# A change to a kernel

A Trainium2 kernel in raw Bass. Each change is traced through the code before it is run; then its result is given, and at the end why.

## The inputs

From the reference program:

~~~python
kernel_name = 'mk_xattn_ffn_d1_seqx_r4_2f1d88'
~~~

The reference program's inputs, by name, type and shape:

~~~text
x: float32 [32, 128, 256]
ctx_1024: float32 [32, 128, 256]
L0_xattn_w_proj: float32 [256, 256]
L0_xattn_b_proj: float32 [256]
L0_ffn_Wr: float32 [8, 256]
L0_ffn_br: float32 [8]
L0_ffn_W1: float32 [8, 1024, 256]
L0_ffn_b1: float32 [8, 1024]
L0_ffn_W2: float32 [8, 256, 1024]
L0_ffn_b2: float32 [8, 256]
~~~

## The kernel

This version passes the check below. Parts that the changes do not touch are left out, as marked.

~~~python
from contextlib import ExitStack
import concourse.bass as bass
from concourse import mybir
P = 128
D = 256
H = 16
DH = D // H
PAIRS = H // 2
NB = 32
TOK = NB * P
E = 8
F = 1024
KC = D // P
FC = F // P
TILES = TOK // P + E - 1
REGION = TOK + P
SPARE = E * REGION
ROW = D + 16
NOWHERE = 1.0e6
SCALE = 1.0 / DH ** 0.5
EPS = 1e-5
F32 = mybir.dt.float32
F32R = mybir.dt.float32r
BF16 = mybir.dt.bfloat16
I32 = mybir.dt.int32
U32 = mybir.dt.uint32
ALU = mybir.AluOpType
ACT = mybir.ActivationFunctionType
# ... lines 29 to 35 stand in the diff
    CONST_WIDTH += _n
RING = (("p2", 1), ("p3", 1), ("p0", 0), ("p1", 0), ("q_a", -1), ("q_b", -1), ("n", 3), ("o", 1))
UNROLL = 4
FIRST_A, LAST_A = -5, NB + 4
LOOP_A = (2, 7)
FIRST_F, LAST_F = -3, TILES + 1
LOOP_F = (1, 9)
def uses_before(step):
    return sum(1 for s in range(FIRST_A, step) for _, lag in RING if 0 <= s - lag < NB)
STEADY = uses_before(UNROLL * LOOP_A[0]) - len(RING) * UNROLL * LOOP_A[0]
class Step:
    def __init__(self, round_, place, count):
        self.round, self.place, self.count = round_, place, count
        self.fixed = isinstance(round_, int)
        self.number = UNROLL * round_ + place
    def has(self, lag, least=0):
        return not self.fixed or least <= self.number - lag < self.count
    def item(self, lag):
        return self.number - lag
    def side(self, lag, n=2):
        return (self.place - lag) % n
    def turn(self, lag, n=2):
        return UNROLL // n * self.round + (self.place - lag) // n
# ... lines 59 to 68 left out
def walk(engine, first, last, loop, count, body):
    for s in range(first, UNROLL * loop[0]):
        body(Step(s // UNROLL, s % UNROLL, count))
    with engine.Fori(loop[0], loop[1]) as round_:
        for place in range(UNROLL):
            body(Step(round_, place, count))
    for s in range(UNROLL * loop[1], last + 1):
        body(Step(s // UNROLL, s % UNROLL, count))
# ... lines 77 to 88 left out
def build(nc, x, ctx_rows, ctx_heads, w_proj_t, b_proj, wr_t, b_r, experts, b1_cols, b2, consts, out):
# ... lines 90 to 92 left out
    with ExitStack() as ctx:
        def sb(name, shape, dt, where=None):
            return (where or ctx).enter_context(nc.sbuf_tensor(name, shape, dt))
        def sem(name):
            return ctx.enter_context(nc.semaphore(name))
        def sems(name):
            return [sem(f"{name}{i}") for i in range(2)]
        psum_s = [ctx.enter_context(nc.psum_tensor(f"scores{h}", [P, PAIRS, P], F32)) for h in range(2)]
        psum_r = [ctx.enter_context(nc.psum_tensor(f"transfer{i}", [P, 512], F32)) for i in range(2)]
        psum_m = [ctx.enter_context(nc.psum_tensor(f"sums{i}", [P, 512], F32)) for i in range(2)]
        cst = sb("cst", [P, CONST_WIDTH], F32)
        def const(name):
            a, b = CONST_COLS[name]
# ... lines 106 to 115 stand in the diff
        b1_sb = sb("b1_sb", [P, E, FC], F32)
        w_sb = sb("w_sb", [P, 4 * E, F], F32)
        taken = sb("taken", [P, E], BF16)
        pad = sb("pad", [P, ROW], F32)
        consts_in = sem("consts_in")
        consts_set = sem("consts_set")
        experts_in = sem("experts_in")
        spare_written = sem("spare_written")
        x_in, row_out = ([sem(f"{n}{i}") for i in range(4)] for n in ("x_in", "row_out"))
        k_in, v_in, xr_in = sems("k_in"), sems("v_in"), sems("xr_in")
        stats1, root1, shift1, norm1 = sem("stats1"), sem("root1"), sem("shift1"), sem("norm1")
        q_lo = sem("q_lo")
        k_neg, k_split, k_ready = sem("k_neg"), sem("k_split"), sem("k_ready")
        scores_done = sems("scores_done")
# ... lines 130 to 136 stand in the diff
        choice, hot_done = sem("choice"), sem("hot_done")
        rank_done, taken_done, place, place_done = sem("rank_done"), sem("taken_done"), sem("place"), sem("place_done")
# ... lines 139 to 147 stand in the diff
            b_r_sb = sb("b_r_sb", [P, E], F32, a)
            x_sb = [sb(f"x_sb{i}", [P, D], F32, a) for i in range(4)]
            xn = sb("xn", [P, D], F32, a)
            q_parts = [sb(f"q_parts{i}", [P, H, 2, 2, DH], F32, a) for i in range(2)]
            q_t = sb("q_t", [P, PAIRS, P], F32R, a)
            k_raw = [sb(f"k_raw{i}", [P, PAIRS, P], F32, a) for i in range(2)]
            k_parts = [sb(f"k_parts{i}", [P, PAIRS, P], F32R, a) for i in range(2)]
            k_t = sb("k_t", [P, PAIRS, 2, P], F32R, a)
            shifted = [sb(f"shifted{i}", [P, PAIRS, P], F32, a) for i in range(2)]
# ... lines 157 to 162 stand in the diff
            x2n = sb("x2n", [P, D], F32, a)
            x2n_t = sb("x2n_t", [P, KC, P], F32, a)
            st1, st2 = sb("st1", [P, 6], F32, a), sb("st2", [P, 6], F32, a)
            mv1, mv2 = ([sb(f"mv{n}{i}", [P, 2], F32, a) for i in range(2)] for n in (1, 2))
            ve1, ve2 = ([sb(f"ve{n}{i}", [P, 1], F32, a) for i in range(2)] for n in (1, 2))
            rs1, rs2 = ([sb(f"rs{n}{i}", [P, 1], F32, a) for i in range(2)] for n in (1, 2))
            nm1, nm2 = ([sb(f"nm{n}{i}", [P, 1], F32, a) for i in range(2)] for n in (1, 2))
            smax = sb("smax", [P, H], F32, a)
            recip = sb("recip", [P, H], F32, a)
            logits = sb("logits", [P, E], F32, a)
            top = sb("top", [P, E], F32, a)
            top_at = sb("top_at", [P, E], U32, a)
            top_f = sb("top_f", [P, 1], F32, a)
            hot = [sb(f"hot{i}", [P, E], BF16, a) for i in range(2)]
            spot_x = sb("spot_x", [P, E], F32, a)
            spot_f = sb("spot_f", [P, 1], F32, a)
            spot_i = [sb(f"spot_i{i}", [P, 1], U32, a) for i in range(4)]
            block = a.enter_context(nc.Block())
            @block.sync
            def _(sp):
                sp.dma_start(cst[:, :], consts).then_inc(consts_in, 16)
                def step(s):
                    if s.has(-1, 1):
                        sp.wait_ge(scores_done[1], s.item(-1))
                    elif s.has(-1):
                        sp.wait_ge(consts_set, CONSTS_SET)
                    elif s.has(0):
                        sp.wait_ge(pv_done, s.item(0) - 1)
                    if s.has(0):
                        p = s.side(0)
                        sp.dma_start(v_one[p][:, :, :].rearrange("p h e -> p (h e)"), ctx_rows[bass.ds(s.item(0) * P, P), :]).then_inc(v_in[p], 16)
# ... lines 194 to 198 left out
                    if s.has(-5):
# ... lines 200 to 202 left out
                        sp.dma_start(x_sb[p][:, :], x_rows[bass.ds(s.item(-5) * P, P), :]).then_inc(x_in[p], 16)
                    if s.has(1):
                        p = s.side(1)
                        if s.has(1, 2):
                            sp.wait_ge(x2_done, s.item(1) - 1)
                        sp.dma_start(xr_sb[p][:, :], x_rows[bass.ds(s.item(1) * P, P), :]).then_inc(xr_in[p], 16)
# ... lines 209 to 221 left out
            def _(pool):
                pool.memset(pad[:, :], 0.0).then_inc(number_set, 1)
                for p in range(4):
                    pool.memset(row[p][:, D:ROW], 0.0).then_inc(number_set, 1)
                pool.wait_ge(consts_in, CONSTS_IN)
                pool.wait_ge(number_set, 5)
                pool.memset(pad[:, D:D + 1], NOWHERE).then_inc(consts_set, 1)
                for p in range(4):
                    pool.tensor_scalar(row[p][:, D:D + 1], const("lane"), float((p - UNROLL) * P), None, ALU.add).then_inc(number_set, 1)
                def step(s):
                    if s.has(3):
                        p = s.side(3)
                        pool.wait_ge(stats2, CHAIN * (s.item(3) + 1))
                        if s.has(3, 2):
                            pool.wait_ge(norm2, s.item(3) - 1)
                        pool.tensor_tensor(rs2[p][:, :], ve2[p][:, :], const("power"), ALU.pow).then_inc(root2, 1)
                    if s.has(-3):
                        q = s.side(-3)
                        pool.wait_ge(stats1, CHAIN * (s.item(-3) + 1))
                        if s.has(-3, 2):
                            pool.wait_ge(norm1, s.item(-3) - 1)
                        pool.tensor_tensor(rs1[q][:, :], ve1[q][:, :], const("power"), ALU.pow).then_inc(root1, 1)
# ... lines 244 to 247 left out
                    if s.has(3):
                        r = s.side(3, 4)
                        if s.has(3, 4):
                            pool.wait_ge(row_out[r], 16 * s.turn(3, 4))
                        else:
                            pool.wait_ge(number_set, 6 + r)
                        pool.tensor_tensor(row[r][:, D:D + 1], row[r][:, D:D + 1], const("round"), ALU.add).then_inc(number_set, 1)
                        pool.tensor_scalar(nm2[p][:, :], mv2[p][:, 0:1], rs2[p][:, 0:1], -1.0, ALU.mult, ALU.mult).then_inc(shift2, 1)
                    if s.has(-3):
                        pool.tensor_scalar(nm1[q][:, :], mv1[q][:, 0:1], rs1[q][:, 0:1], -1.0, ALU.mult, ALU.mult).then_inc(shift1, 1)
                    if s.has(-2):
                        p = s.side(-2)
                        pool.wait_ge(k_neg, s.item(-2) + 1)
                        pool.tensor_tensor(k_parts[p][:, :, :], k_raw[p][:, :, :], k_parts[p][:, :, :].bitcast(F32), ALU.add
# ... lines 262 to 265 left out
                        x_heads = xn[:, :].rearrange("p (h d) -> p h d", h=H)
                        pool.tensor_tensor(lo[0], x_heads, hi[0], ALU.subtract).then_inc(q_lo, 1)
                    if s.has(5):
                        pool.wait_ge(number_set, NUMBERS + s.item(5) + 1)
                        pool.wait_ge(place_done, s.item(5) + 1)
                    if s.has(-2):
                        pool.tensor_tensor(lo[1], x_heads, hi[1], ALU.subtract).then_inc(q_lo, 1)
                    if s.has(5):
                        r = s.side(5, 4)
                        pool.indirect_dma_start(
                            out=routed, out_offset=bass.IndirectOffsetOnAxis(ap=spot_i[r][:, 0:1], axis=0),
                            in_=row[r][:, :], in_offset=None).then_inc(row_out[r], 16)
                walk(pool, FIRST_A, LAST_A, LOOP_A, NB, step)
                for p in range(4):
                    pool.wait_ge(row_out[p], 16 * (NB // 4))
                pool.wait_ge(spare_written, 16)
            @block.scalar
            def _(act):
                act.dma_start(b_proj_sb[:, :], spread(b_proj, 0, P)).then_inc(consts_in, 16)
                act.dma_start(w_proj_sb[:, :, :], w_proj_t.rearrange("(c p) n -> p c n", p=P)).then_inc(consts_in, 16)
                act.dma_start(wr_sb[:, :, :], wr_t.rearrange("(c p) n -> p c n", p=P)).then_inc(consts_in, 16)
                act.dma_start(b_r_sb[:, :], spread(b_r, 0, P)).then_inc(consts_in, 16)
                act.dma_start(b1_sb[:, :, :], b1_cols).then_inc(consts_in, 16)
                act.wait_ge(consts_set, CONSTS_SET)
# ... lines 290 to 297 left out
                def step(s):
                    if s.has(1):
                        if s.has(1, 1):
                            act.wait_ge(pv_done, s.item(1))
                        for n in range(2, 4):
                            read_ring(s, f"p{n}", p_t[:, 4 * n:4 * n + 4, :], ACT.Exp, scale=SCALE)
                    if s.has(3):
                        p, r = s.side(3), s.side(3, 4)
                        act.wait_ge(shift2, s.item(3) + 1)
                        if s.has(3, 1):
                            act.wait_ge(ring_full, s.ring("n", 1) + 1)
                        act.activation(x2n[:, :], row[r][:, 0:D], ACT.Identity, bias=nm2[p][:, 0:1], scale=rs2[p][:, 0:1]).then_inc(norm2, 1)
                    if s.has(-2):
# ... lines 311 to 313 left out
                            act.wait_ge(ring_full, s.ring("q_b", 1) + 1)
                        act.activation(q_parts[p][:, :, :, 0, :].bitcast(F32R),
                                       spread(x_sb[r][:, :].rearrange("p (h d) -> p h d", h=H), 2, 2),
                                       ACT.Identity, bias=nm1[p][:, 0:1], scale=rs1[p][:, 0:1])
                        if s.has(-2, 1):
                            act.wait_ge(q_lo, 2 * s.item(-2))
                        act.activation(xn[:, :], x_sb[r][:, :], ACT.Identity, bias=nm1[p][:, 0:1], scale=rs1[p][:, 0:1]).then_inc(norm1, 1)
                    if s.has(-3):
                        p = s.side(-3)
                        act.wait_ge(k_in[p], 32 * (s.turn(-3) + 1))
# ... lines 324 to 332 stand in the diff
                        if s.has(-1, 1):
                            act.wait_ge(scores_done[1], s.item(-1))
                        for n, name in enumerate(("q_a", "q_b")):
                            read_ring(s, name, q_t[:, 4 * n:4 * n + 4, :], ACT.Copy)
                    if s.has(3):
                        if s.has(3, 1):
                            act.wait_ge(logits_done, s.item(3))
                        read_ring(s, "n", x2n_t[:, :, :], ACT.Copy)
                    if s.has(1):
                        if s.has(1, 1):
                            act.wait_ge(proj_done, s.item(1))
                        read_ring(s, "o", o_t[:, :, :], ACT.Copy)
                walk(act, FIRST_A, LAST_A, LOOP_A, NB, step)
            @block.tensor
            def _(pe):
                pe.wait_ge(consts_in, CONSTS_IN)
                pe.wait_ge(consts_set, CONSTS_SET)
                def transposes(s, name, parts):
                    n = s.ring(name)
                    if not s.fixed or n >= 2:
                        pe.wait_ge(ring_read, n - 1)
                    for c, part in enumerate(parts):
                        last = pe.transpose(psum_r[s.bank(name)][:, P * c:P * c + P], part, ident)
                    last.then_inc(ring_full, 1)
                def scores(s, half):
                    if s.has(-1, 1):
                        pe.wait_ge(shifted_done[half], s.item(-1))
                    for j in range(PAIRS // 2):
                        pair = PAIRS // 2 * half + j
                        last = pe.matmul(psum_s[half][:, 2 * j:2 * j + 2, :], q_t[:, pair, :], k_t[:, pair, :, :],
# ... lines 363 to 369 stand in the diff
                            transposes(s, f"p{n}", [shifted[1][:, 4 * n - 8 + j, :] for j in range(4)])
                    if s.has(2):
                        pe.wait_ge(o_done, s.item(2) + 1)
                    if s.has(5):
                        b = s.item(5)
# ... lines 375 to 393 stand in the diff
                        last.then_inc(proj_done, 1)
                    if s.has(1):
# ... lines 396 to 413 stand in the diff
                        transposes(s, "q_a", [parts[:, j, :] for j in range(4)])
                        transposes(s, "q_b", [parts[:, j, :] for j in range(4, 8)])
# ... lines 416 to 442 stand in the diff
                dve.tensor_tensor(rest, b_proj_sb[:, :], b_proj_parts[:, :], ALU.subtract).then_inc(split, 1)
                dve.tensor_scalar(kept, b_proj_parts[:, :], const("part0"), None, ALU.mult).then_inc(split, 1)
                dve.wait_ge(split, 3)
                dve.tensor_copy(b_proj_parts[:, :], rest).then_inc(split, 1)
                dve.wait_ge(split, 4)
                dve.scalar_tensor_tensor(out=kept, in0=b_proj_parts[:, :], scalar=const("part1"), in1=kept,
                                         op0=ALU.mult, op1=ALU.add).then_inc(split, 1)
                dve.tensor_tensor(rest, rest, b_proj_parts[:, :], ALU.subtract).then_inc(split, 1)
                dve.wait_ge(split, 6)
                dve.scalar_tensor_tensor(out=kept, in0=rest, scalar=const("part2"), in1=kept,
                                         op0=ALU.mult, op1=ALU.add).then_inc(split, 1)
                dve.wait_ge(split, 7)
                dve.tensor_copy(b_proj_parts[:, :], kept).then_inc(consts_set, 1)
                dve.wait_ge(consts_set, CONSTS_SET)
                def largest(s, half):
                    b = s.item(0)
                    dve.wait_ge(scores_done[half], b + 1)
                    if s.has(0, 1):
                        dve.wait_ge(shifted_done[half], b)
                    dve.tensor_reduce(smax[:, 8 * half:8 * half + 8], psum_s[half][:, :, :], AX.X, ALU.max).then_inc(row_max, 1)
                def shift(s, half):
                    b = s.item(0)
                    dve.wait_ge(row_max, 2 * b + half + 1)
                    if s.has(0, 1):
                        dve.wait_ge(ring_full, (s.ring("p3") if half else s.ring("p1", 1)) + 1)
# ... lines 468 to 474 stand in the diff
                        largest(s, 0)
                    if n4:
                        dve.wait_ge(logits_done, b4 + 1)
                    if n5:
                        h5 = hot[s.side(5)][:, :]
                        dve.wait_ge(rank_done, b5 + 1)
                        if s.has(5, 1):
                            dve.wait_ge(place_done, b5)
                        dve.tensor_tensor_reduce(spot_x[:, :], small[:, 0:E], h5, 1.0, 0.0, ALU.mult, ALU.add,
                                                 spot_f[:, :]).then_inc(place, 1)
                    if n4:
# ... lines 486 to 492 stand in the diff
                    if n4:
                        dve.max(top[:, :], logits[:, :]).then_inc(choice, 1)
                        dve.wait_ge(choice, 3 * b4 + 1)
                    if n0:
                        shift(s, 0)
                    if n4:
                        dve.max_index(top_at[:, :], top[:, :], logits[:, :]).then_inc(choice, 1)
                    if n2:
                        r2 = s.side(2, 4)
                        dve.wait_ge(proj_done, b2_ + 1)
                        dve.wait_ge(xr_in[s.side(2)], 16 * (s.turn(2) + 1))
                        if s.has(2, 4):
                            dve.wait_ge(row_out[r2], 16 * s.turn(2, 4))
                        dve.tensor_tensor(row[r2][:, 0:D], psum_m[1][:, 0:D], xr_sb[s.side(2)][:, :], ALU.add).then_inc(x2_done, 1)
                    if n4:
                        dve.wait_ge(choice, 3 * b4 + 2)
                        dve.tensor_copy(top_f[:, :], top_at[:, 0:1]).then_inc(choice, 1)
                    if nw:
                        dve.wait_ge(x_in[s.side(-4, 4)], 16 * (s.turn(-4, 4) + 1))
                        if s.has(-4, 1):
                            dve.wait_ge(stats1, CHAIN * bw)
# ... lines 514 to 520 stand in the diff
                    if n2:
                        dve.wait_ge(x2_done, b2_ + 1)
                        if s.has(2, 1):
                            dve.wait_ge(stats2, CHAIN * b2_)
                        dve.bn_stats(st2[:, :], row[r2][:, 0:D]).then_inc(stats2, 1)
                    if nw:
                        dve.wait_ge(stats1, CHAIN * bw + 1)
                        if s.has(-4, 2):
                            dve.wait_ge(shift1, bw - 1)
                    if n0:
# ... lines 531 to 561 stand in the diff
            w_now = [sb(f"w_now{i}", [P, KC, F], F32, f) for i in range(2)]
            b1_now = [sb(f"b1_now{i}", [P, FC], F32, f) for i in range(2)]
            t_in = [sb(f"t_in{i}", [P, ROW], F32, f) for i in range(4)]
            t_res = [sb(f"t_res{i}", [P, D + 1], F32, f) for i in range(2)]
            t_id = [sb(f"t_id{i}", [P, 1], U32, f) for i in range(2)]
            t_n = [sb(f"t_n{i}", [P, D], F32, f) for i in range(2)]
            t_nt = [sb(f"t_nt{i}", [P, KC, P], F32, f) for i in range(2)]
            hid = [sb(f"hid{i}", [P, FC, P], F32, f) for i in range(2)]
            t_out = [sb(f"t_out{i}", [P, D], F32, f) for i in range(2)]
            st = sb("st", [P, 6], F32, f)
            mv = sb("mv", [P, 2], F32, f)
            ve = sb("ve", [P, 1], F32, f)
            rs = sb("rs", [P, 1], F32, f)
            count = sb("count", [P, E], F32, f)
# ... lines 576 to 592 left out
            counted, plan, pads_placed, pads_out, tables = (
                sem("counted"), sem("plan"), sem("pads_placed"), sem("pads_out"), sem("tables"))
            b2_in = sem("b2_in")
            t_loaded, t_done = [sem(f"t_loaded{i}") for i in range(4)], sems("t_done")
            t_root = sem("t_root")
            t_ln, t_kept, t_turned, t_turned_read = sem("t_ln"), sem("t_kept"), sem("t_turned"), sem("t_turned_read")
            w1_set, b1_set = sem("w1_set"), sem("b1_set")
            hid_done, hid_read, y_done, y_read = sem("hid_done"), sem("hid_read"), sem("y_done"), sem("y_read")
            block = f.enter_context(nc.Block())
            @block.sync
            def _(sp):
# ... lines 604 to 606 left out
                def step(s):
                    if s.has(-3):
                        p = s.side(-3, 4)
                        row = sp.value_load(tile_row[0:1, bass.ds(s.item(-3), 1)], min_val=0, max_val=SPARE)
                        if s.has(-3, 4):
                            sp.wait_ge(t_kept, 2 * (s.item(-3) - 3))
                        sp.dma_start(t_in[p][:, :], routed[bass.ds(row, P), :]).then_inc(t_loaded[p], 16)
                walk(sp, FIRST_F, LAST_F, LOOP_F, TILES, step)
            @block.gpsimd
            def _(pool):
# ... lines 617 to 621 left out
                def step(s):
                    if s.has(2):
                        pool.wait_ge(y_read, 2 * (s.item(2) + 1))
                    if s.has(-2):
                        pool.wait_ge(t_ln, (CHAIN + 1) * s.item(-2) + CHAIN)
                        pool.tensor_tensor(rs[:, :], ve[:, :], const("power"), ALU.pow).then_inc(t_root, 1)
# ... lines 628 to 636 left out
            def _(act):
                def step(s):
                    if s.has(-1):
# ... lines 640 to 643 left out
                        act.activation(t_nt[p][:, :, :], psum_r[p][:, 0:D].rearrange("p (c t) -> p c t", c=KC), ACT.Copy).then_inc(t_turned_read, 1)
# ... lines 645 to 655 left out
            def _(pe):
                pe.matmul(psum_m[0][:, 0:E], ones_bf[:, :], taken[:, :], start=True, stop=True).then_inc(counted, 1)
                pe.wait_ge(tables, 2)
                pe.wait_ge(experts_in, 16 * NB)
                def step(s):
                    if s.has(-1):
                        b, p = s.item(-1), s.side(-1)
                        pe.wait_ge(t_ln, (CHAIN + 1) * (b + 1))
                        if s.has(-1, 2):
                            pe.wait_ge(t_turned_read, b - 1)
                        for c in range(KC):
                            last = pe.transpose(psum_r[p][:, P * c:P * c + P], t_n[p][:, P * c:P * c + P], ident)
                        last.then_inc(t_turned, 1)
                    if s.has(1):
# ... lines 670 to 675 left out
                        for c in range(FC):
                            if c % 4 == 0:
                                pe.wait_ge(hid_read, FC * b + c + 4)
                            w2 = w_sb[:, bass.ds(4 * e + 2 + c // 4, 1), D * (c % 4):D * (c % 4 + 1)].rearrange("p a d -> p (a d)")
                            last = pe.matmul(psum_m[p][:, 0:D], hid[p][:, c, :], w2, start=(c == 0), stop=(c == FC - 1))
                        last.then_inc(y_done, 1)
                    if s.has(0):
# ... lines 683 to 687 left out
                        for c in range(FC):
                            for k in range(KC):
                                last = pe.matmul(psum_s[p][:, c, :], w_now[p][:, k, P * c:P * c + P], t_nt[p][:, k, :],
                                                 start=(k == 0), stop=(k == KC - 1))
                            if c % 4 == 3:
                                last.then_inc(hid_done, 1)
                walk(pe, FIRST_F, LAST_F, LOOP_F, TILES, step)
            @block.vector
            def _(dve):
                at = [0]
                def then(ins):
                    ins.then_inc(plan, 1)
# ... lines 700 to 706 stand in the diff
                then(dve.tensor_tensor(over[:, :, :], repeat_last(count[:, :], TOK // P), spread(const("full_rows"), 1, E), ALU.is_gt))
                then(dve.tensor_reduce(tiles_of[:, :], over[:, :, :], AX.X, ALU.add))
                then(dve.tensor_tensor_scan(tiles_to[:, :], tiles_of[:, :], tiles_of[:, :], 0.0, ALU.add, ALU.bypass))
                then(dve.tensor_tensor(tiles_at[:, :], tiles_to[:, :], tiles_of[:, :], ALU.subtract))
                then(dve.scalar_tensor_tensor(out=region_less[:, :], in0=tiles_at[:, :], scalar=-float(P), in1=const("region"),
                                              op0=ALU.mult, op1=ALU.add))
                then(dve.tensor_tensor(past[:, :, :], spread(tiles_to[:, :], 1, TILES), repeat_last(const("tile"), E), ALU.is_le))
                then(dve.tensor_reduce(expert_f[:, :], past[:, :, :], AX.X, ALU.add))
                then(dve.tensor_tensor(is_expert[:, :, :], repeat_last(expert_f[:, :], E), spread(const("expert"), 1, TILES), ALU.is_equal))
                then(dve.tensor_tensor(row_part[:, :, :], is_expert[:, :, :], spread(region_less[:, :], 1, TILES), ALU.mult))
                then(dve.tensor_reduce(row_f[:, :], row_part[:, :, :], AX.X, ALU.add))
                then(dve.tensor_tensor(row_g[:, :], row_f[:, :], const("tile_row"), ALU.add))
                then(dve.tensor_scalar(row_h[:, :], expert_f[:, :], float(E), float(SPARE), ALU.is_ge, ALU.mult))
                then(dve.tensor_tensor(row_k[:, :], row_g[:, :], row_h[:, :], ALU.add))
                dve.tensor_scalar(tile_row[:, :], row_k[:, :], float(SPARE), None, ALU.min).then_inc(tables, 1)
                dve.tensor_scalar(tile_expert[:, :], expert_f[:, :], float(E - 1), None, ALU.min).then_inc(tables, 1)
# ... lines 723 to 725 left out
                def step(s):
                    if s.has(-2):
                        b, p, p4 = s.item(-2), s.side(-2), s.side(-2, 4)
                        base = (CHAIN + 1) * b
                        dve.wait_ge(t_loaded[p4], 16 * (s.turn(-2, 4) + 1))
                        if s.has(-2, 1):
                            dve.wait_ge(t_ln, base)
                        dve.bn_stats(st[:, :], t_in[p4][:, 0:D]).then_inc(t_ln, 1)
# ... lines 734 to 740 left out
                    if s.has(-2):
                        dve.bn_aggr(mv[:, :], st[:, :]).then_inc(t_ln, 1)
                        dve.wait_ge(t_ln, base + 2)
                        dve.tensor_scalar(ve[:, :], mv[:, 1:2], EPS, None, ALU.add).then_inc(t_ln, 1)
                    if s.has(0):
# ... lines 746 to 749 left out
                        dve.tensor_tensor(t_res[r][:, 0:D], t_in[r4][:, 0:D], b2_sb[:, bass.ds(e0, 1), :].rearrange("p a d -> p (a d)"),
                                          ALU.add).then_inc(t_kept, 1)
                        dve.tensor_copy(t_res[r][:, D:D + 1], t_in[r4][:, D:D + 1]).then_inc(t_kept, 1)
                    if s.has(-2):
# ... lines 754 to 756 left out
                        dve.tensor_scalar(t_n[p][:, :], t_in[p4][:, 0:D], mv[:, 0:1], rs[:, 0:1], ALU.subtract, ALU.mult).then_inc(t_ln, 1)
                    if s.has(1):
                        q = s.side(1)
                        dve.wait_ge(y_done, s.item(1) + 1)
                        if s.has(1, 2):
                            dve.wait_ge(t_done[q], 16 * s.turn(1))
                        dve.wait_ge(t_kept, 2 * (s.item(1) + 1))
                        dve.tensor_tensor(t_out[q][:, :], psum_m[q][:, 0:D], t_res[q][:, 0:D], ALU.add).then_inc(y_read, 1)
                        dve.tensor_copy(t_id[q][:, :], t_res[q][:, D:D + 1]).then_inc(y_read, 1)
                    if s.has(-1):
                        if s.has(-1, 2):
                            dve.wait_ge(hid_read, FC * (s.item(-1) - 1))
                        dve.tensor_copy(b1_now[s.side(-1)][:, :], b1_sb[:, bass.ds(e, 1), :].rearrange("p a c -> p (a c)")).then_inc(b1_set, 1)
                walk(dve, FIRST_F, LAST_F, LOOP_F, TILES, step)
def constants():
    import numpy as np
    t = np.zeros((P, CONST_WIDTH), np.float32)
    def put(name, value):
        a, b = CONST_COLS[name]
        t[:, a:b] = value
    lane = np.arange(P)
# ... lines 778 to 784 stand in the diff
    put("tile", np.arange(TILES)[None])
    put("tile_row", P * np.arange(TILES)[None])
    put("minus_hi", -(lane // 32 % 2)[:, None])
    put("lane", lane[:, None])
    put("power", -0.5)
    put("round", UNROLL * P)
    for part in range(3):
        put(f"part{part}", (lane == part)[:, None])
    return t
def kernel(x, ctx_1024, L0_xattn_w_proj, L0_xattn_b_proj, L0_ffn_Wr, L0_ffn_br, L0_ffn_W1, L0_ffn_b1, L0_ffn_W2, L0_ffn_b2):
    import numpy as np
    import concourse.bacc as bacc
    from concourse.bass_utils import run_bass_kernel_spmd
    x = np.asarray(x)
    ctx = np.asarray(ctx_1024)
    heads = ctx.reshape(NB, P, PAIRS, 2, DH).transpose(0, 3, 4, 2, 1)
    w1 = np.asarray(L0_ffn_W1).transpose(0, 2, 1).reshape(E, 2, P, F)
    w2 = np.asarray(L0_ffn_W2).transpose(0, 2, 1).reshape(E, 2, FC // 2, P, D).transpose(0, 1, 3, 2, 4).reshape(E, 2, P, F)
    arrays = {
        "x": x,
        "ctx_rows": np.concatenate([ctx.reshape(TOK, H, DH), np.ones((TOK, H, 1), ctx.dtype)], axis=2).reshape(TOK, H * (DH + 1)),
        "ctx_heads": heads,
        "w_proj_t": np.asarray(L0_xattn_w_proj).T,
        "b_proj": np.asarray(L0_xattn_b_proj).reshape(1, D),
        "wr_t": np.asarray(L0_ffn_Wr).T,
        "b_r": np.asarray(L0_ffn_br).reshape(1, E),
        "experts": np.concatenate([w1, w2], axis=1).reshape(4 * E, P, F),
        "b1_cols": np.asarray(L0_ffn_b1).reshape(E, FC, P).transpose(2, 0, 1),
        "b2": np.asarray(L0_ffn_b2).reshape(1, E * D),
        "consts": constants(),
    }
    arrays = {f"in_{k}": np.ascontiguousarray(v) for k, v in arrays.items()}
    nc = bacc.Bacc("TRN2", target_bir_lowering=False, num_devices=1)
    args = [nc.dram_tensor(k, v.shape, mybir.dt.from_np(v.dtype), kind="ExternalInput").ap() for k, v in arrays.items()]
    out = nc.dram_tensor("out", (NB, P, D), F32, kind="ExternalOutput").ap()
# ... lines 820 to 822 left out
~~~

## The check

Each version is built for the chip and then run in the instruction-level simulator with its race detector on. The run must end, and the outputs must be finite and agree with the reference within bounds. A version can fail by a data race, a semaphore race, a deadlock, NaN or inf, wrong values, a read of memory that it has not written, or a refusal by the build. The simulator fills memory that was never written with NaN and refuses most reads of bytes that still belong to an earlier tile.

## Change 1, to the kernel above

~~~diff
--- before.py
+++ after.py
@@ -29,7 +29,7 @@
 AX = mybir.AxisListType
 CONST_COLS = {}
 CONST_WIDTH = 0
-for _name, _n in (("ident", P), ("before", P), ("region", E), ("region_once", E), ("pad_row", E), ("expert", E),
+for _name, _n in (("ident", P), ("before", P), ("region", E), ("taken_first", E), ("count_back", E), ("pad_row", E), ("expert", E),
                   ("full_rows", TOK // P), ("tile", TILES), ("tile_row", TILES), ("minus_hi", 1), ("lane", 1), ("power", 1), ("round", 1),
                   ("part0", 1), ("part1", 1), ("part2", 1)):
     CONST_COLS[_name] = (CONST_WIDTH, CONST_WIDTH + _n)
@@ -106,10 +106,7 @@
             return cst[:, a:b]
         ident = const("ident")
         before = sb("before", [P, P], BF16)
-        ones = sb("ones", [P, P], F32)
         ones_bf = sb("ones_bf", [P, P], BF16)
-        region_once = sb("region_once", [P, E], BF16)
-        b_r_once = sb("b_r_once", [P, E], F32)
         b_proj_parts = sb("b_proj_parts", [P, D], BF16)
         w_proj_sb = sb("w_proj_sb", [P, KC, D], F32)
         wr_sb = sb("wr_sb", [P, KC, E], F32)
@@ -130,7 +127,8 @@
         row_max = sem("row_max")
         shifted_done = sems("shifted_done")
         ring_full, ring_read = sem("ring_full"), sem("ring_read")
-        pv_done, recip_done, o_done = sem("pv_done"), sem("recip_done"), sem("o_done")
+        pv_done, pv_read, back_done = sem("pv_done"), sem("pv_read"), sem("back_done")
+        recip_done, o_done = sem("recip_done"), sem("o_done")
         proj_done, x2_done = sem("proj_done"), sem("x2_done")
         stats2, root2, shift2, norm2 = sem("stats2"), sem("root2"), sem("shift2"), sem("norm2")
         logits_done, logits_read = sem("logits_done"), sem("logits_read")
@@ -139,9 +137,10 @@
         number_set = sem("number_set")
         CHAIN = 3
         CONSTS_IN = 16 * 6
-        CONSTS_SET = 9
+        CONSTS_SET = 7
         NUMBERS = 9
         SMALL = 384
+        QUAD = 4
         a = ExitStack()
         with a:
             b_proj_sb = sb("b_proj_sb", [P, D], F32, a)
@@ -157,6 +156,7 @@
             p_t = sb("p_t", [P, H, P], F32, a)
             v_one = [sb(f"v_one{i}", [P, H, DH + 1], F32, a) for i in range(2)]
             xr_sb = [sb(f"xr_sb{i}", [P, D], F32, a) for i in range(2)]
+            pv_t = sb("pv_t", [P, H // QUAD, P], F32, a)
             o_sb = sb("o_sb", [P, H, DH], F32, a)
             o_t = sb("o_t", [P, KC, P], F32, a)
             row = [sb(f"row{i}", [P, ROW], F32, a) for i in range(4)]
@@ -324,9 +324,12 @@
                         if s.has(-3, 2):
                             act.wait_ge(k_ready, 32 * (s.item(-3) - 1))
                         act.activation(k_parts[p][:, :, :], k_raw[p][:, :, :], ACT.Copy, scale=const("minus_hi")).then_inc(k_neg, 1)
+                    if s.has(1):
+                        act.wait_ge(pv_done, s.item(1) + 1)
+                        if s.has(1, 1):
+                            act.wait_ge(back_done, s.item(1))
+                        act.activation(pv_t[:, :, :], psum_m[0][:, :].rearrange("p (g t) -> p g t", t=P), ACT.Copy).then_inc(pv_read, 1)
                     if s.has(0):
-                        if s.has(0, 1):
-                            act.wait_ge(pv_done, s.item(0))
                         for n in range(2):
                             read_ring(s, f"p{n}", p_t[:, 4 * n:4 * n + 4, :], ACT.Exp, scale=SCALE)
                     if s.has(-1):
@@ -363,7 +366,7 @@
                                          start=True, stop=True)
                     last.then_inc(scores_done[half], 1)
                 def step(s):
-                    small = psum_m[0][:, SMALL:SMALL + 2 * E]
+                    small = psum_m[1][:, SMALL:SMALL + 2 * E]
                     if s.has(1):
                         pe.wait_ge(shifted_done[1], s.item(1) + 1)
                         for n in range(2, 4):
@@ -375,19 +378,18 @@
                         pe.wait_ge(hot_done, b + 1)
                         if s.has(5, 1):
                             pe.wait_ge(taken_done, b)
+                            pe.wait_ge(place, b)
                         pe.matmul(small[:, 0:E], before[:, :], hot[s.side(5)][:, :], start=True, stop=False)
-                        pe.matmul(small[:, 0:E], ones_bf[:, :], region_once[:, :], start=False, stop=False)
                         pe.matmul(small[:, 0:E], ones_bf[:, :], taken[:, :], start=False, stop=True).then_inc(rank_done, 1)
                     if s.has(4):
                         pe.wait_ge(ring_read, s.ring("n", 1) + 1)
+                        if s.has(4, 1):
+                            pe.wait_ge(logits_read, s.item(4))
                         for c in range(KC):
-                            pe.matmul(small[:, E:2 * E], x2n_t[:, c, :], wr_sb[:, c, :], start=(c == 0), stop=False)
-                        pe.matmul(small[:, E:2 * E], ones[:, :], b_r_once[:, :], start=False, stop=True).then_inc(logits_done, 1)
+                            last = pe.matmul(small[:, E:2 * E], x2n_t[:, c, :], wr_sb[:, c, :], start=(c == 0), stop=(c == KC - 1))
+                        last.then_inc(logits_done, 1)
                     if s.has(2):
-                        b = s.item(2)
                         pe.wait_ge(ring_read, s.ring("o", 1) + 1)
-                        if s.has(2, 1):
-                            pe.wait_ge(x2_done, b)
                         pe.matmul(psum_m[1][:, 0:D], ones_bf[:, :], b_proj_parts[:, :], start=True, stop=False)
                         for c in range(KC):
                             last = pe.matmul(psum_m[1][:, 0:D], o_t[:, c, :], w_proj_sb[:, c, :], start=False, stop=(c == KC - 1))
@@ -396,18 +398,28 @@
                         b = s.item(1)
                         pe.wait_ge(ring_read, s.ring("p3") + 1)
                         pe.wait_ge(v_in[s.side(1)], 16 * (s.turn(1) + 1))
-                        if s.has(4):
-                            pe.wait_ge(logits_read, s.item(4) + 1)
-                        if s.has(5):
-                            pe.wait_ge(place, s.item(5) + 1)
+                        if s.has(1, 1):
+                            pe.wait_ge(pv_read, b)
                         for h in range(H):
-                            last = pe.matmul(psum_m[0][:, (DH + 1) * h:(DH + 1) * (h + 1)], p_t[:, h, :], v_one[s.side(1)][:, h, :],
+                            j, g = h % QUAD, h // QUAD
+                            last = pe.matmul(psum_m[0][32 * j:32 * j + DH + 1, P * g:P * g + P], v_one[s.side(1)][:, h, :], p_t[:, h, :],
                                              start=True, stop=True)
                         last.then_inc(pv_done, 1)
                     if s.has(0):
                         pe.wait_ge(shifted_done[0], s.item(0) + 1)
                         for n in range(2):
                             transposes(s, f"p{n}", [shifted[0][:, 4 * n + j, :] for j in range(4)])
+                    if s.has(1):
+                        pe.wait_ge(pv_read, s.item(1) + 1)
+                        if s.has(2):
+                            pe.wait_ge(x2_done, s.item(2) + 1)
+                        if s.has(4):
+                            pe.wait_ge(logits_read, s.item(4) + 1)
+                        if s.has(5):
+                            pe.wait_ge(place, s.item(5) + 1)
+                        for g in range(H // QUAD):
+                            last = pe.transpose(psum_m[1][:, P * g:P * g + P], pv_t[:, g, :], ident)
+                        last.then_inc(back_done, 1)
                     if s.has(-1):
                         pe.wait_ge(q_lo, 2 * (s.item(-1) + 1))
                         parts = q_parts[s.side(-1)][:, :, :, :, :].rearrange("p (j h) c s d -> p j (h c s d)", h=2)
@@ -416,27 +428,24 @@
                     if s.has(3):
                         pe.wait_ge(norm2, s.item(3) + 1)
                         transposes(s, "n", [x2n[:, P * c:P * c + P] for c in range(KC)])
+                    if s.has(1):
+                        pe.wait_ge(o_done, s.item(1) + 1)
+                        flat = o_sb[:, :, :].rearrange("p h d -> p (h d)")
+                        transposes(s, "o", [flat[:, P * c:P * c + P] for c in range(KC)])
                     if s.has(-1):
                         pe.wait_ge(ring_read, s.ring("q_b") + 1)
                         pe.wait_ge(k_ready, 32 * (s.item(-1) + 1))
                         scores(s, 0)
-                    if s.has(1):
-                        pe.wait_ge(o_done, s.item(1) + 1)
-                        flat = o_sb[:, :, :].rearrange("p h d -> p (h d)")
-                        transposes(s, "o", [flat[:, P * c:P * c + P] for c in range(KC)])
-                    if s.has(-1):
                         scores(s, 1)
                 walk(pe, FIRST_A, LAST_A, LOOP_A, NB, step)
             @block.vector
             def _(dve):
                 dve.memset(k_t[:, :, :, :].bitcast(F32), 0.0).then_inc(consts_set, 1)
-                dve.memset(taken[:, :], 0.0).then_inc(consts_set, 1)
-                dve.memset(ones[:, :], 1.0).then_inc(consts_set, 1)
+                dve.memset(psum_m[0][:, :], 0.0).then_inc(consts_set, 1)
                 dve.memset(ones_bf[:, :], 1.0).then_inc(consts_set, 1)
                 dve.wait_ge(consts_in, CONSTS_IN)
                 dve.tensor_copy(before[:, :], const("before")).then_inc(consts_set, 1)
-                dve.tensor_copy(region_once[:, :], const("region_once")).then_inc(consts_set, 1)
-                dve.tensor_scalar(b_r_once[:, :], b_r_sb[:, :], const("part0"), None, ALU.mult).then_inc(consts_set, 1)
+                dve.tensor_copy(taken[:, :], const("taken_first")).then_inc(consts_set, 1)
                 split, rest, kept = sem("split"), o_sb[:, :, :].rearrange("p h d -> p (h d)"), xr_sb[1][:, :]
                 dve.tensor_copy(b_proj_parts[:, :], b_proj_sb[:, :]).then_inc(split, 1)
                 dve.wait_ge(split, 1)
@@ -468,7 +477,7 @@
                     dve.tensor_tensor(shifted[half][:, :, :], psum_s[half][:, :, :],
                                       repeat_last(smax[:, 8 * half:8 * half + 8], P), ALU.subtract).then_inc(shifted_done[half], 1)
                 def step(s):
-                    small = psum_m[0][:, SMALL:SMALL + 2 * E]
+                    small = psum_m[1][:, SMALL:SMALL + 2 * E]
                     n0, n1, n2, n4, n5, nw = (s.has(lag) for lag in (0, 1, 2, 4, 5, -4))
                     b1_, b2_, b4, b5, bw = (s.item(lag) for lag in (1, 2, 4, 5, -4))
                     if n0:
@@ -486,7 +495,7 @@
                         if s.has(4, 1):
                             dve.wait_ge(choice, 3 * b4)
                             dve.wait_ge(hot_done, b4)
-                        dve.tensor_copy(logits[:, :], small[:, E:2 * E]).then_inc(logits_read, 1)
+                        dve.tensor_tensor(logits[:, :], small[:, E:2 * E], b_r_sb[:, :], ALU.add).then_inc(logits_read, 1)
                         dve.wait_ge(logits_read, b4 + 1)
                     if n5:
                         dve.tensor_tensor(taken[:, :], taken[:, :], h5, ALU.add).then_inc(taken_done, 1)
@@ -514,7 +523,7 @@
                         dve.bn_stats(st1[:, :], x_sb[s.side(-4, 4)][:, :]).then_inc(stats1, 1)
                     if n5:
                         dve.wait_ge(place, b5 + 1)
-                        dve.tensor_copy(spot_i[s.side(5, 4)][:, :], spot_f[:, :]).then_inc(place_done, 1)
+                        dve.tensor_scalar(spot_i[s.side(5, 4)][:, :], spot_f[:, :], float(E // 2 * REGION), None, ALU.add).then_inc(place_done, 1)
                     if n4:
                         dve.wait_ge(choice, 3 * b4 + 3)
                         dve.tensor_scalar(hot[s.side(4)][:, :], const("expert"), top_f[:, 0:1], None, ALU.is_equal).then_inc(hot_done, 1)
@@ -531,31 +540,31 @@
                         largest(s, 1)
                     if nw:
                         dve.bn_aggr(mv1[s.side(-4)][:, :], st1[:, :]).then_inc(stats1, 1)
+                    if n2:
+                        dve.wait_ge(stats2, CHAIN * b2_ + 1)
+                        if s.has(2, 2):
+                            dve.wait_ge(shift2, b2_ - 1)
+                    if n0:
+                        shift(s, 1)
+                    if n2:
+                        dve.bn_aggr(mv2[s.side(2)][:, :], st2[:, :]).then_inc(stats2, 1)
+                    if nw:
+                        dve.wait_ge(stats1, CHAIN * bw + 2)
+                        dve.tensor_scalar(ve1[s.side(-4)][:, :], mv1[s.side(-4)][:, 1:2], EPS, None, ALU.add).then_inc(stats1, 1)
                     if n1:
-                        sums = psum_m[0][:, 0:H * (DH + 1)].rearrange("p (h e) -> p h e", h=H)
-                        dve.wait_ge(pv_done, b1_ + 1)
+                        sums = psum_m[1][:, :].rearrange("p (h e) -> p h e", h=H)
+                        dve.wait_ge(back_done, b1_ + 1)
                         if s.has(1, 1):
                             dve.wait_ge(o_done, b1_)
                         dve.reciprocal(recip[:, :], sums[:, :, DH]).then_inc(recip_done, 1)
                     if n2:
-                        dve.wait_ge(stats2, CHAIN * b2_ + 1)
-                        if s.has(2, 2):
-                            dve.wait_ge(shift2, b2_ - 1)
+                        dve.wait_ge(stats2, CHAIN * b2_ + 2)
+                        dve.tensor_scalar(ve2[s.side(2)][:, :], mv2[s.side(2)][:, 1:2], EPS, None, ALU.add).then_inc(stats2, 1)
                     if n1:
                         dve.wait_ge(recip_done, b1_ + 1)
                         if s.has(1, 1):
                             dve.wait_ge(ring_full, s.ring("o", 1) + 1)
                         dve.tensor_tensor(o_sb[:, :, :], sums[:, :, 0:DH], repeat_last(recip[:, :], DH), ALU.mult).then_inc(o_done, 1)
-                    if n2:
-                        dve.bn_aggr(mv2[s.side(2)][:, :], st2[:, :]).then_inc(stats2, 1)
-                    if nw:
-                        dve.wait_ge(stats1, CHAIN * bw + 2)
-                        dve.tensor_scalar(ve1[s.side(-4)][:, :], mv1[s.side(-4)][:, 1:2], EPS, None, ALU.add).then_inc(stats1, 1)
-                    if n0:
-                        shift(s, 1)
-                    if n2:
-                        dve.wait_ge(stats2, CHAIN * b2_ + 2)
-                        dve.tensor_scalar(ve2[s.side(2)][:, :], mv2[s.side(2)][:, 1:2], EPS, None, ALU.add).then_inc(stats2, 1)
                 walk(dve, FIRST_A, LAST_A, LOOP_A, NB, step)
         with ExitStack() as f:
             b2_sb = sb("b2_sb", [P, E, D], F32, f)
@@ -700,7 +709,7 @@
                     at[0] += 1
                     dve.wait_ge(plan, at[0])
                 dve.wait_ge(counted, 1)
-                then(dve.tensor_copy(count[:, :], psum_m[0][:, 0:E]))
+                then(dve.tensor_tensor(count[:, :], psum_m[0][:, 0:E], const("count_back"), ALU.add))
                 then(dve.tensor_tensor(pad_f[:, :], count[:, :], const("pad_row"), ALU.add))
                 for e in range(E):
                     dve.tensor_copy(pad_i[e][:, :], pad_f[:, e:e + 1]).then_inc(pads_placed, 1)
@@ -778,7 +787,8 @@
     put("ident", np.eye(P))
     put("before", lane[:, None] < lane[None, :])
     put("region", REGION * np.arange(E)[None])
-    put("region_once", (lane == 0)[:, None] * REGION * np.arange(E)[None])
+    put("taken_first", REGION // P * (np.arange(E)[None] - E // 2))
+    put("count_back", REGION * (E // 2 - np.arange(E)[None]))
     put("pad_row", REGION * np.arange(E)[None] + lane[:, None])
     put("expert", np.arange(E)[None])
     put("full_rows", P * np.arange(TOK // P)[None])
~~~

### Trace

1. The diff, hunk by hunk.
- Constants: `region_once` gives way to `taken_first` and `count_back`.
- `ones`, `region_once` and `b_r_once` are dropped; `pv_read` and `back_done` are new; `CONSTS_SET` goes 9 to 7; `QUAD = 4`; `pv_t` is [128, 4, 128] F32.
- ScalarE: a new copy of `psum_m[0]` into `pv_t`; the `pv_done` wait before p0/p1 is removed.
- TensorE: `small` moves to `psum_m[1][:, 384:400]`; the rank matmul gains a `place` wait and the logits a `logits_read` wait; the projection loses its `x2_done` wait; PV is transposed into `psum_m[0]`; four back-transposes fill `psum_m[1]`; the "o" transposes move before the scores.
- VectorE: memset of `psum_m[0]`; `taken` is seeded; the bias is added on DVE; an offset is added to `spot_i`; `sums` is read from `psum_m[1]`; the tail is reordered; `count` is corrected.

2. Does `CONSTS_SET` add up? Before: k_t, taken, ones, ones_bf, before, region_once, b_r_once, b_proj_parts, and Pool's pad memset make 9. After: k_t, psum_m[0], ones_bf, before, taken, b_proj_parts and pad make 7, which matches.

3. Routing arithmetic. REGION = 4224 and REGION // P = 33, so `taken_first` runs from -132 to 99. One lane gains at most 32, so |taken| stays at or under 132, exact in bf16. Summed over 128 lanes the seed gives 4224·(e−4); adding `E // 2 * REGION` = 16896 gives 4224·e plus the rank, the old value. The negative intermediate stays in fp32 `spot_f`. `count_back` = 4224·(4−e) cancels the seed in `count`. The bias now reaches `logits` through one PSUM input and `b_r_sb`, loaded before `CONSTS_IN`.

4. PV layout. lhsT `v_one[:, h, :]` is [128, 17], rhs `p_t[:, h, :]` is [128, 128]; the output covers partitions 32j to 32j+16 for j = 0..3, so starts 0, 32, 64, 96. The Trainium skill, TensorE: Matmul & The Clock Gate, allows column tile positions at exactly those partitions, taken from the output's start. Each matmul has `start=True, stop=True`, so cleared bits harm nothing. Partitions 32j+17 to 32j+31 hold the memset's zeros, and PE waits `consts_set` 7 before its first matmul. After transposing group g, column 128g+32j+e holds head 4g+j, element e. `sums` has h=16, e=32, so index h·32 = 128g+32j, and `sums[:, :, 16]` is the ones column.

5. In the attention loop `psum_m[0]` now has one writer and one reader. ACT waits `pv_done` b+1; PV of item b waits `pv_read` b. `pv_t` is rewritten after `back_done` b and read after `pv_read` b+1. Both directions close.

6. The removed ACT wait. At step t the p0/p1 reads overwrite `p_t[:, 0:8]`, which PV of item t−1 reads. The new block just above waits `pv_done` ≥ item(1)+1 = t, the same value. At t = 0 no earlier PV exists.

7. `psum_m[1]` is one bank of 512 fp32 shared by rank (384:392), logits (392:400), projection (0:256) and the back-transposes (0:512). PE order at step t: rank, logits, projection, back-transposes. DVE order: spot, logits add, x2 add, then reciprocal and the `o_sb` multiply.

8. Back-transposes against step t's readers: they wait `x2_done`, `logits_read` and `place`, each at item+1. Closed.

9. Step t's first writes against step t−1's `sums` reads. Before the rank matmul stands `pe.wait_ge(o_done, s.item(2) + 1)`, the multiply of item t−2, which DVE runs at step t−1. It follows the reciprocal through `recip_done`. At t = 34 no `sums` read exists at step 33 except none (item 32 is out of range), and the t = 33 wait covers item 31. The x2 read of step t−1 is covered because step t−1's back-transposes waited on it; at the tail, t = 33 has projection item 31, and step 32's back block waited `x2_done` 31. At t = 34, rank item 29 follows DVE's x2 read of step 33 with has(1) false at 33: its waits are `hot_done` 30, the is_equal of item 29 at DVE step 33, which comes after the x2 add only in queue order and the `choice` chain.

10. Within one step, is the spot read kept apart from later PE writes to the bank? Take t = 10. PE writes rank item 5 and increments `rank_done` to 6. DVE runs `dve.wait_ge(logits_done, b4 + 1)` = 7 first, then reads `small[:, 0:8]` and `small[:, 8:16]`. So logits have finished. In the earlier code nothing else wrote `psum_m[0]` until PV, which waited `logits_read` and `place`.

11. Now the projection follows the logits directly: `pe.wait_ge(ring_read, s.ring("o", 1) + 1)` and then `pe.matmul(psum_m[1][:, 0:D], ones_bf, b_proj_parts, start=True, ...)`. That ring read is ACT's last act of step 9. PE has already waited `ring_read` for "n" of step 9 and nothing in the projection block names `logits_read` or `place`. The `logits_read` wait at the logits matmul is item(4) = 6, the previous step's read; `place` at the rank is 5, also the previous one. Meanwhile DVE, released by `logits_done` 7, reads columns 384:400 of the same bank on all 128 partitions while PE streams three matmuls of 256 columns into 0:256. No semaphore orders the two in either direction: DVE's `proj_done` wait comes later, before the x2 add.

12. Do disjoint columns help? The Trainium skill, PSUM — Partial Sum Buffer, states that a TensorE write and a VectorE read on one bank and quadrant collide even at different addresses, and that guarding goes by bank, not address. The first occurrence is t = 4: logits item 0, DVE's add after `logits_done` 1, and the projection of item 2 unordered with it. It recurs through t = 33. The bytes themselves do not overlap, and `start=True` clears bits only, so values survive where timing is kind.

13. Deadlock from the reorder? PE's "o" block at step t waits `o_done` t, which needs `back_done` t, issued earlier in the step, which needs ACT's copy, needing `pv_done` t. ACT reaches the copy after waits on `shift2` and `q_lo` chains from earlier steps. Ring order: PE now fills q_a, q_b, n, o before waiting `ring_read` for q_b, matching RING. The "o" transposes wait the read of q_b, which ACT does after `scores_done[1]` of step t−1. DVE's `largest` at step t needs scores of step t−1. DVE's `shift(s, 1)` waits `ring_full` for p3, PE's first block. No cycle appears. The body of `s.ring` and `read_ring` is left out.

14. Weighing. Counts, layout, initial writes and the ring close. The one open fault is the projection's write to bank `psum_m[1]` against DVE's logits and spot reads of the same bank, unordered at every step from 4 on, so it does not depend on a rare schedule. The forecast is a data race of the PSUM bank kind; a detector tracking only bytes would let it pass.

Verdict before the run: it fails with a data race (chance of passing: 17 in 100).

### Result

The version failed with a data race.

~~~text
PsumBankConflict: PSUM bank conflict (core 0): DVE READ(sums1) and the earlier PE WRITE(sums1) both use PSUM bank 7, partitions 0-31, and nothing orders them: the earlier instruction is PE instruction #223 and engine DVE is only synchronized with PE instructions through #220.
Prior Instruction I-1883 :  PE Matmult out=[dt.float32@sums1_set:[[512, 128], [1, 256]]] in=[dt.float32@w_proj_sb_set+256:[[512, 128], [1, 256]], dt.float32@o_t_set+128:[[256, 128], [1, 128]]] start_tensor_calc=False stop_tensor_calc=True tile_size=(128, 128) tile_position=(0, 0)  update:S[proj_done]++1
Current Instruction I-3353 : DVE TensorTensor wait:S[logits_done]>=1 out=[dt.float32@logits_set:[[8, 128], [1, 8]]] in=[dt.float32@sums1_set+392:[[512, 128], [1, 8]], dt.float32@b_r_sb_set:[[8, 128], [1, 8]]] op=AluOpType.add  update:S[logits_read]++1
~~~

## Trying a fix

Trace steps 11 and 12 found this. PE #223 is the projection ending in `proj_done`; the DVE add waits only `logits_done` >= 1, covering PE through #220, both on `sums1`, bank 7. Moving the `logits_read` and `place` waits ahead of the projection orders both reads.

~~~diff
--- before.py
+++ after.py
@@ -391,4 +391,8 @@
                     if s.has(2):
                         pe.wait_ge(ring_read, s.ring("o", 1) + 1)
+                        if s.has(4):
+                            pe.wait_ge(logits_read, s.item(4) + 1)
+                        if s.has(5):
+                            pe.wait_ge(place, s.item(5) + 1)
                         pe.matmul(psum_m[1][:, 0:D], ones_bf[:, :], b_proj_parts[:, :], start=True, stop=False)
                         for c in range(KC):
@@ -414,8 +418,4 @@
                         if s.has(2):
                             pe.wait_ge(x2_done, s.item(2) + 1)
-                        if s.has(4):
-                            pe.wait_ge(logits_read, s.item(4) + 1)
-                        if s.has(5):
-                            pe.wait_ge(place, s.item(5) + 1)
                         for g in range(H // QUAD):
                             last = pe.transpose(psum_m[1][:, P * g:P * g + P], pv_t[:, g, :], ident)
~~~

Both reads of `small` now finish before the projection writes the bank. The back-transposes keep that order, since every step with items at lags 1 and 4 or 5 also has one at lag 2. The reads need only rank, logits and earlier work, so no deadlock appears. The main risk is a conflict hidden so far, such as rank of step 34 after the last x2 read, ordered by DVE queue order behind `hot_done`. Chance of passing: 83 in 100.

The patched version passed the check.

The run confirms that the two moved waits order both `small` reads before the projection; the patched version was not run on a chip. The patch cures the fault. It gives up the overlap of the projection with those reads, and holds back what TensorE issues behind it. A `proj_done` wait on VectorE ahead of the two reads would be another place. Whether the `place` wait alone was needed, no run tested.

## Why change 1 failed

The rule is in the Trainium skill, PSUM — Partial Sum Buffer: two engines on one bank and quadrant at once collide, even at disjoint columns. Before the change `small` lay in `psum_m[0]`, whose next writer, PV, waited on `logits_read` and `place`.

A chip would be harmed (not run): where the accesses overlap, that page gives `PSUM_COLLISION`, status 1004 and mostly wrong reads.

The trace in hindsight. Steps 11 and 12 decided it, naming the reported pair at its first occurrence. Step 14's "unordered at every step from 4 on" is too wide: item 31 is projected at step 33, so the pair runs from 4 to 33, as step 12 says. Step 9 left open the rank write at step 34 against step 33's x2 read, resting on queue order; the patched version leaves that as it was and passed. Steps 11 and 13 leaned on the left-out `ring` and `read_ring`. The result settles step 14's doubt: the checker tracks banks, not only bytes.

To carry over. When a small matmul output is moved into a PSUM bank that another matmul group writes, list each TensorE write to that bank, in a quadrant that is read, issued after the one the reader waits on, and check that a semaphore orders it with the VectorE or ScalarE read; disjoint columns do not separate them.
